# A change to a kernel

A Trainium2 kernel in raw Bass. Each change is traced through the code before it is run; then its result is given, and at the end why.

## The inputs

The reference program's inputs, by name, type and shape:

~~~text
x: float32 [8, 128, 128]
cond_1024: float32 [8, 128]
ctx_1024: float32 [8, 120, 128]
L0_xcond_w_ada: float32 [128, 1152]
L0_xcond_b_ada: float32 [1152]
L0_xcond_w_qkv: float32 [128, 384]
L0_xcond_b_qkv: float32 [384]
L0_xcond_w_so: float32 [128, 128]
L0_xcond_b_so: float32 [128]
L0_xcond_w_q: float32 [128, 128]
L0_xcond_b_q: float32 [128]
L0_xcond_w_kv: float32 [128, 256]
L0_xcond_b_kv: float32 [256]
L0_xcond_w_co: float32 [128, 128]
L0_xcond_b_co: float32 [128]
L0_xcond_w_m1: float32 [128, 1024]
L0_xcond_b_m1: float32 [1024]
L0_xcond_w_m2: float32 [512, 128]
L0_xcond_b_m2: float32 [128]
L1_xcond_W_mod: float32 [128, 768]
L1_xcond_b_mod: float32 [768]
L1_xcond_W_qkv: float32 [128, 384]
L1_xcond_b_qkv: float32 [384]
L1_xcond_W_proj: float32 [128, 128]
L1_xcond_b_proj: float32 [128]
L1_xcond_W_qc: float32 [128, 128]
L1_xcond_b_qc: float32 [128]
L1_xcond_W_kvc: float32 [128, 256]
L1_xcond_b_kvc: float32 [256]
L1_xcond_W_cproj: float32 [128, 128]
L1_xcond_b_cproj: float32 [128]
L1_xcond_W_mlp1: float32 [128, 512]
L1_xcond_b_mlp1: float32 [512]
L1_xcond_W_mlp2: float32 [512, 128]
L1_xcond_b_mlp2: float32 [128]
L2_xcond_Wq: float32 [128, 128]
L2_xcond_bq: float32 [128]
L2_xcond_Wkv: float32 [128, 256]
L2_xcond_bkv: float32 [256]
L2_xcond_Wp: float32 [128, 128]
L2_xcond_bp: float32 [128]
L2_xcond_Wss_q: float32 [128, 256]
L2_xcond_bss_q: float32 [256]
L2_xcond_Wss_kv: float32 [128, 256]
L2_xcond_bss_kv: float32 [256]
L3_xcond_ln1_w: float32 [256, 128]
L3_xcond_ln1_b: float32 [256]
L3_xcond_ln2_w: float32 [256, 128]
L3_xcond_ln2_b: float32 [256]
L3_xcond_ln3_w: float32 [256, 128]
L3_xcond_ln3_b: float32 [256]
L3_xcond_qkv_w: float32 [384, 128]
L3_xcond_sa_out_w: float32 [128, 128]
L3_xcond_q_w: float32 [128, 128]
L3_xcond_k_w: float32 [128, 128]
L3_xcond_v_w: float32 [128, 128]
L3_xcond_ca_out_w: float32 [128, 128]
L3_xcond_ffn_w1: float32 [512, 128]
L3_xcond_ffn_b1: float32 [512]
L3_xcond_ffn_w2: float32 [128, 512]
L3_xcond_ffn_b2: float32 [128]
~~~

## The kernel

This version passes the check below. Parts that the changes do not touch are left out, as marked.

~~~python
from contextlib import ExitStack
import numpy as np
import concourse.bass as bass
from concourse import mybir
F32 = mybir.dt.float32
BF16 = mybir.dt.bfloat16
ALU = mybir.AluOpType
ACT = mybir.ActivationFunctionType
AX = mybir.AxisListType.X
B, L, C, LC = 8, 128, 128, 120
H = 16
D = C // H
G = 4
J = H // G
SHIFT = 32
HID = 512
CH = HID // C
SCALE = float(D) ** -0.5
S = H // 2
R = 2 * D
PARTS = 3
Q_SLOTS = [(0, 3, 2), (0, 2, 1)]
K_SLOTS = [(0, 1, 3), (1, 1, 3), (2, 1, 2)]
TAKEN = -3.0e38
MODS = ["L0a", "L0c", "L0m", "L1a", "L1m", "L2q", "L2kv", "L31", "L32", "L33"]
GATED = 5
NMOD = len(MODS)
NVEC = 2 * NMOD + GATED
FIRST = [0, NMOD, 2 * NMOD]
VECS = FIRST + [v for v in range(NVEC) if v not in FIRST]
class Blk:
    def __init__(self, kind, name, mod=None, eps=1e-6, windows=1, ctx=None, rope=False, bias=True, gate=None, act=None):
        self.kind, self.name, self.mod, self.eps, self.windows = kind, name, mod, eps, windows
        self.ctx, self.rope, self.bias, self.gate, self.act = ctx, rope, bias, gate, act
        self.attn = kind != "mlp"
        self.keys = LC if ctx is not None else L
BLOCKS = [
    Blk("soft", "sa0", mod=0, windows=2, gate=0),
    Blk("topk", "xa0", mod=1, ctx=0, gate=1),
    Blk("mlp", "ml0", mod=2, gate=2, act=ACT.Silu),
    Blk("soft", "sa1", mod=3, gate=3),
    Blk("soft", "xa1", ctx=1),
    Blk("mlp", "ml1", mod=4, gate=4, act=ACT.Gelu_apprx_tanh),
    Blk("soft", "xa2", mod=5, eps=1e-5, ctx=2),
    Blk("soft", "sa3", mod=7, eps=1e-5, rope=True, bias=False),
    Blk("soft", "xa3", mod=8, eps=1e-5, ctx=0, rope=True, bias=False),
    Blk("mlp", "ml3", mod=9, eps=1e-5, act=ACT.Gelu),
]
NBLK = len(BLOCKS)
FIRST_MLP = [k.attn for k in BLOCKS].index(False)
BIASED = [n for n, k in enumerate(BLOCKS) if k.bias and k.attn]
WCOL = {}
# ... lines 53 to 59 left out
WTOT = _at
WSPLIT = [WCOL["xa0", "q"], WCOL["ml0", "w1"], WCOL["sa1", "q"], WCOL["xa2", "q"], WTOT]
BCOL = {}
# ... lines 63 to 69 left out
BTOT = _at
CCOL = {"ident": 0, "headmask": 128, "sel": 130, "cos": 146, "sin": 274, "cosc": 402, "sinc": 522}
CTOT = 642
def build(nc, x, cond_t, ctx_n, ctx_t, wmod, bmod, wts, bias, consts, out, scratch):
    with ExitStack() as ctx:
        def sb(name, shape, dt=F32):
            return ctx.enter_context(nc.sbuf_tensor(name, shape, dt))
        def sem(name):
            return ctx.enter_context(nc.semaphore(name))
        def sems(name, n=G):
            return [sem(f"{name}{i}") for i in range(n)]
        bank_a = [ctx.enter_context(nc.psum_tensor(f"bank_a{i}", [128, 512], F32)) for i in range(2)]
        bank_b = [ctx.enter_context(nc.psum_tensor(f"bank_b{i}", [128, 512], F32)) for i in range(2)]
        bank_o = ctx.enter_context(nc.psum_tensor("bank_o", [128, 512], F32))
        bank_p = ctx.enter_context(nc.psum_tensor("bank_p", [128, 512], F32))
        bank_f = ctx.enter_context(nc.psum_tensor("bank_f", [128, 512], F32))
        bank_m = ctx.enter_context(nc.psum_tensor("bank_m", [128, 512], F32))
# ... lines 87 to 133 left out
        rec = sb("rec", [128, H])
# ... lines 135 to 161 left out
        t8_done, tmr_done, t16_done, s3_done, mask_done, p_done = (
            sems("t8_done"), sems("tmr_done"), sems("t16_done"), sems("s3_done"), sems("mask_done"), sems("p_done"))
        b_done, pt_done, pv_done = sems("b_done"), sems("pt_done"), sems("pv_done", G - 1)
        o_done, o_free = sem("o_done"), sem("o_free")
        otn_done, rec_done, on_done, ont_done, ontc_done = (
            sem("otn_done"), sem("rec_done"), sem("on_done"), sem("ont_done"), sem("ontc_done"))
# ... lines 168 to 170 left out
        def before(n, *kinds):
            return B * sum(k.kind in kinds for k in BLOCKS[:n])
        def all_(n):
            return B * n
        def xadd_(n):
            return all_(n) + 1
        def attn_(n):
            return before(n, "soft", "topk")
        def soft_(n):
            return before(n, "soft")
        def topk_(n):
            return before(n, "topk")
        def mlp_(n):
            return before(n, "mlp")
        def cross_(n):
            return B * sum(k.ctx is not None for k in BLOCKS[:n])
        def rope_(n):
            return B * sum(k.rope for k in BLOCKS[:n])
        class At:
            def __init__(self, eng, n, c, i=None, held=None):
                self.eng, self.n, self.c, self.i, self.held = eng, n, c, i, held
                self.k, self.u = BLOCKS[n], c % 2
            def value(self, scale, add):
                if self.i is None:
                    return scale * self.c + add
                key = (scale, scale * self.c + add)
                if key not in self.held:
                    self.held[key] = self.eng.snap(self.i * (2 * scale) + key[1])
                    self.eng.compute_val(self.held[key])
                return self.held[key]
            def span(self, width, at=0):
                return bass.ds(self.value(width, at), width)
            def one(self, at):
                return bass.ds(self.value(1, at), 1)
            def wait(self, semaphore, base, back=0, carry=None):
                count = self.count(base, back)
                if carry and self.i is not None:
                    self.eng.wait_ge(*carry)
                self.wait_count(semaphore, count)
            def count(self, base, back=0):
                return self.value(1, base + 1 - back)
            def wait_count(self, semaphore, count):
                if self.i is not None or count > 0:
                    self.eng.wait_ge(semaphore, count)
            def wait_dma(self, semaphores, base, dmas, back=0):
                self.wait_count(semaphores[self.u], self.count_dma(base, dmas, back))
            def count_dma(self, base, dmas, back=0):
                unit = 16 * dmas
                return self.value(unit // 2, unit * (base // 2 + 1 - back // 2) - unit // 2 * self.u)
            @property
            def first(self):
                return self.i is None and self.c == 0
        def pipeline(eng, step, extra=None):
            def fixed(n, c):
                n, c = n + c // B, c % B
                return At(eng, n, c) if 0 <= n < NBLK else None
            near = (-1, 0, 1, 2, 3)
            def one(n, c):
                step(*(fixed(n, c + d) for d in near))
                if extra:
                    extra(n, c)
# ... lines 232 to 242 left out
        def w(k, what, n=C, at=0):
            c = WCOL[k.name, what] + at
            return w_sb[:, c:c + n]
        def bcol(k, what, at=0):
            c = BCOL[k.name, what] + at
            return b_sb[:, c:c + 1]
        def heads4(ap, n):
            return ap.rearrange("p (j n) -> p j n", n=n)
        def part(t, i):
            return t[:].rearrange("f (q p t) -> f q p t", q=2, p=PARTS)[:, :, i, :]
        def both(t):
            return t[:].rearrange("f (q t) -> f q t", q=2)
# ... lines 255 to 334 left out
            def rstd_of(a):
                u = a.u
                a.wait(aggr_done, all_(a.n), carry=(pads_made, 1))
                a.wait(xn_done, all_(a.n), 2, carry=(pads_made, 1))
                nc.gpsimd.tensor_scalar(vareps[:, u:u + 1], mv[:, 2 * u + 1:2 * u + 2], a.k.eps, None, ALU.add).then_inc(eps_done, 1)
                a.wait(eps_done, all_(a.n))
                nc.gpsimd.tensor_tensor(rstd[:, u:u + 1], vareps[:, u:u + 1], half_neg[:, 0:1], ALU.pow).then_inc(rstd_done, 1)
            def context_of(a):
                if a.k.ctx is None:
                    return
                if a.k.ctx and a.first:
                    pool.wait_ge(c_out, 10)
                if a.k.ctx == 0 and a.first:
                    pool.wait_ge(ctx_in, 32)
                a.wait(proj_done, all_(a.n), 2)
                nc.gpsimd.tensor_copy(cslot[a.u][:], ctx_sb[a.k.ctx][:, a.span(LC)]).then_inc(ctx_copied, 1)
            def low_part(a):
                if not a.k.attn:
                    return
                u = a.u
                a.wait(pm_done, attn_(a.n))
                nc.gpsimd.tensor_tensor(part(parts[u], 2), both(pres[u]), part(parts[u], 1), ALU.subtract).then_inc(parts_done, 1)
            def keep_top(a):
                if a.k.kind != "topk":
                    return
                for g in range(G):
                    cols = slice(g * J * LC, (g + 1) * J * LC)
                    a.wait(s3_done[g], topk_(a.n), carry=(pads_made, 1))
                    nc.gpsimd.tensor_scalar(s3[:, cols], s3[:, cols], TAKEN, None, ALU.is_le).then_inc(mask_done[g], 1)
                    a.wait(mask_done[g], topk_(a.n))
                    a.wait(a_free[g], attn_(a.n))
                    a.wait(b_done[g], attn_(a.n), 1)
                    nc.gpsimd.tensor_tensor(pn[:, cols], ex[:, cols], s3[:, cols], ALU.mult).then_inc(p_done[g], 1)
            def step(done, now, nxt, aft, far):
                rope = aft is not None and aft.k.rope
                if aft is not None and not rope:
                    low_part(aft)
                if far is not None:
                    rstd_of(far)
                if rope:
                    low_part(aft)
                if far is not None:
                    context_of(far)
                if nxt is not None:
                    keep_top(nxt)
            pipeline(pool, step, lambda n, c: context((0, 5, 6, 7).index(c)) if n == 0 and c >= 0 else None)
        @block.scalar
        def _(sc):
# ... lines 383 to 389 left out
            def context():
                for i in range(2):
                    sc.wait_ge(c_tr, i + 1)
                    nc.scalar.activation(ctx_sb[1][:, i * 4 * LC:(i + 1) * 4 * LC], bank_m[:, 0:4 * LC], ACT.Copy).then_inc(c_out, 1)
                kv = MODS.index("L2kv")
                for b in range(B):
                    if b % 4 == 0:
                        sc.wait_ge(c_tr, 3 + b // 4)
                    nc.scalar.activation(
                        ctx_sb[2][:, b * LC:(b + 1) * LC], bank_m[:, b % 4 * LC:(b % 4 + 1) * LC], ACT.Identity,
                        bias=mods[:, (NMOD + kv) * B + b:(NMOD + kv) * B + b + 1],
                        scale=mods[:, kv * B + b:kv * B + b + 1]).then_inc(c_out, 1)
            def modulate(a):
                a.wait(xnt_done, all_(a.n))
                a.wait(proj_done, all_(a.n), 2)
                if a.k.mod is None:
                    nc.scalar.activation(ht[a.u][:], bank_p[:, 0:L], ACT.Copy).then_inc(ht_done, 1)
                else:
                    nc.scalar.activation(ht[a.u][:], bank_p[:, 0:L], ACT.Identity, bias=mods[:, a.one((NMOD + a.k.mod) * B)],
                                         scale=mods[:, a.one(a.k.mod * B)]).then_inc(ht_done, 1)
            def qk_out(a):
                if not a.k.attn or a.k.rope:
                    return
                u, n, k = a.u, a.k.keys, a.k
                a.wait(qkp_done, attn_(a.n))
                a.wait(parts_done, attn_(a.n), 2)
                if a.first and a.n == 0:
                    sc.wait_ge(pads_made, 1)
                nc.scalar.activation(qk[u][:, 0:L], bank_p[:, 0:L], ACT.Identity, bias=bcol(k, "q"))
                nc.scalar.activation(qk[u][:, L:L + n], bank_p[:, L:L + n], ACT.Identity, bias=bcol(k, "k")).then_inc(qk_done, 1)
            def high_part(a):
                if not a.k.attn:
                    return
                u, base = a.u, attn_(a.n)
                a.wait(qk_done, base)
                a.wait_dma(parts_out, base, 1, 2)
                nc.scalar.activation(part(parts[u], 0), both(qk[u]), ACT.Copy).then_inc(ph_done, 1)
            def v_out(a):
# ... lines 428 to 430 left out
                a.wait(proj_done, all_(a.n))
                a.wait(o_done, all_(a.n), 2)
                for wd in range(k.windows):
                    rows = slice(64 * wd, 64 * wd + 64) if k.windows == 2 else slice(0, n)
                    dst = vwin[wd][u] if k.windows == 2 else vpad[u]
                    for j in range(J):
                        last = nc.scalar.activation(
# ... lines 438 to 440 left out
            def maxima_out(a):
                if a.k.kind != "soft":
                    return
                a.wait(mpt_done, soft_(a.n))
                a.wait(b_done[G - 1], attn_(a.n), 1)
                nc.scalar.activation(mt[0:3 * H, :], bank_m[0:3 * H, 0:L // 2].bitcast(BF16), ACT.Copy).then_inc(mt_done, 1)
            def weights_out(a, g):
                a.wait(b_done[g], attn_(a.n))
                if g == 1:
                    a.wait(o_done, all_(a.n), 1)
                else:
                    a.wait(pv_done[g - 2 if g else 2], attn_(a.n), 0 if g else 1)
                if a.k.kind == "soft":
                    n, q = (128, 64) if a.k.windows == 2 else (a.k.keys, L)
                    nc.scalar.activation(pt[g % 2][0:n, 0:J * q], bank_b[g % 2][0:n, 0:J * q], ACT.Exp, scale=SCALE).then_inc(pt_done[g], 1)
                else:
                    nc.scalar.activation(pt[g % 2][0:LC, :], bank_b[g % 2][0:LC, :], ACT.Copy).then_inc(pt_done[g], 1)
            def top_exp(a, g):
                a.wait(tmr_done[g], topk_(a.n))
                a.wait(p_done[g], topk_(a.n), 1)
                for j in range(J):
                    h = g * J + j
                    last = nc.scalar.activation(ex[:, h * LC:(h + 1) * LC], bank_a[g % 2][:, j * LC:(j + 1) * LC], ACT.Exp,
                                                bias=nbias[:, h:h + 1], scale=SCALE)
                last.then_inc(a_free[g], 1)
            def hidden_out(a):
                if a.k.attn:
                    return
                u, k = a.u, a.k
                a.wait(proj_done, all_(a.n))
                a.wait(o_done, all_(a.n), 2)
                for c in range(CH):
                    last = nc.scalar.activation(act[u][:, c * L:(c + 1) * L], bank_b[u][:, c * L:(c + 1) * L], k.act, bias=bcol(k, "b1", c))
                last.then_inc(act_done, 1)
            def gated(a, dst, src):
                k = a.k
                if k.gate is not None:
                    return nc.scalar.activation(dst, src, ACT.Identity, bias=gbias[:, a.one(k.gate * B)],
                                                scale=mods[:, a.one((2 * NMOD + k.gate) * B)])
                if k.bias:
                    return nc.scalar.activation(dst, src, ACT.Identity, bias=bprime[:, a.n:a.n + 1])
                return nc.scalar.activation(dst, src, ACT.Copy)
            def result_out(a):
                a.wait(o_done, all_(a.n))
                if a.k.attn:
                    a.wait(otn_done, attn_(a.n), 1)
                    nc.scalar.activation(ot[:], bank_o[:, 0:2 * L], ACT.Copy).then_inc(o_free, 1)
                else:
                    a.wait(yb_done, all_(a.n), 1)
                    gated(a, yt[:], bank_o[:, 0:L]).then_inc(o_free, 1)
            def heads_out(a):
                if not a.k.attn:
                    return
                a.wait(ont_done, attn_(a.n))
                nc.scalar.activation(ont[:], bank_f[:, 0:L], ACT.Copy).then_inc(ontc_done, 1)
            def branch_out(a):
                if not a.k.attn:
                    return
                a.wait(y_done, attn_(a.n))
                gated(a, yt[:], bank_f[:, 0:L]).then_inc(yt_done, 1)
# ... lines 501 to 550 left out
        def _(ve):
# ... lines 552 to 562 left out
            def add_biases(bank, lo, hi):
                return nc.vector.tensor_tensor(
                    mods[:, lo * B:hi * B].rearrange("p (v b) -> p v b", b=B), bank[:, lo * B:hi * B].rearrange("p (v b) -> p v b", b=B),
                    bmod_sb[:, lo:hi, None].broadcast_to([128, hi - lo, B]), ALU.add)
# ... lines 567 to 574 left out
            def other_modulations():
                ve.wait_ge(mods_mm, 2)
                for lo, hi in ((1, NMOD), (NMOD + 1, 2 * NMOD), (2 * NMOD + 1, NVEC)):
                    last = add_biases(bank_o, lo, hi)
                last.then_inc(mods_add, 1)
                ve.wait_ge(mods_add, 2)
                nc.vector.tensor_scalar(mods[:, B:NMOD * B], mods[:, B:NMOD * B], 1.0, None, ALU.add).then_inc(mods_made, 1)
            def stats(a):
                u = a.u
                if a.n:
                    a.wait(xadd_done, xadd_(a.n - 1))
                a.wait(rstd_done, all_(a.n), 2)
                nc.vector.bn_stats(stat[:, 6 * u:6 * u + 6], x_sb[:, a.span(C)]).then_inc(st_done, 1)
                a.wait(st_done, all_(a.n), carry=(x_in, 32))
                nc.vector.bn_aggr(mv[:, 2 * u:2 * u + 2], stat[:, 6 * u:6 * u + 6]).then_inc(aggr_done, 1)
            def normalise(a):
                u = a.u
                a.wait(rstd_done, all_(a.n))
                a.wait(xnt_done, all_(a.n), 2)
                nc.vector.tensor_scalar(xn[u][:], x_sb[:, a.span(C)], mv[:, 2 * u:2 * u + 1], rstd[:, u:u + 1],
                                        ALU.subtract, ALU.mult).then_inc(xn_done, 1)
# ... lines 596 to 609 left out
            def rotate_sum(a):
                if not (a.k.attn and a.k.rope):
                    return
                n, base = L + a.k.keys, rope_(a.n)
                a.wait(ropec_done, base)
                a.wait(ropes_done, base)
                a.wait(parts_done, attn_(a.n), 2)
                nc.vector.tensor_tensor(qk[a.u][:, 0:n], ropec[:, 0:n], ropes[:, 0:n], ALU.add).then_inc(qk_done, 1)
            def split_qk(a):
                if not a.k.attn:
                    return
                u, base = a.u, attn_(a.n)
                a.wait(ph_done, base)
                a.wait(parts_done, base, 2)
                nc.vector.tensor_tensor(both(pres[u]), both(qk[u]), part(parts[u], 0), ALU.subtract).then_inc(pr_done, 1)
                a.wait(pr_done, base)
                nc.vector.tensor_copy(part(parts[u], 1), both(pres[u])).then_inc(pm_done, 1)
            def spread(a):
                if not a.k.attn:
                    return
                u = a.u
                a.wait_dma(q_in, attn_(a.n), len(Q_SLOTS))
                a.wait(b_done[G - 1], attn_(a.n), 2)
                for j in range(2):
                    last = nc.vector.tensor_scalar(qbd[u][:, j * S * L:(j + 1) * S * L], qst[u][:], headmask[j], None, ALU.mult)
                last.then_inc(qbd_done, 1)
            def maximum(a, g):
                n = L // a.k.windows if a.k.ctx is None else LC
                a.wait(a_done[g], attn_(a.n))
                a.wait(mparts_done, soft_(a.n), 1)
                nc.vector.tensor_reduce(nmax[:, g * J:(g + 1) * J], heads4(bank_a[g % 2][:, 0:J * n], n), AX, ALU.max,
                                        negate=True).then_inc(a_free[g], 1)
            def split(a):
                base = soft_(a.n)
                for g in range(G):
                    a.wait(a_free[g], attn_(a.n))
                a.wait(mpt_done, base, 1)
                nc.vector.tensor_copy(mparts[:, 0:H], nmax[:]).then_inc(m1_done, 1)
                a.wait(m1_done, base)
                nc.vector.tensor_tensor(mres[:], nmax[:], mparts[:, 0:H], ALU.subtract).then_inc(r1_done, 1)
                a.wait(r1_done, base)
                nc.vector.tensor_copy(mparts[:, H:2 * H], mres[:]).then_inc(m2_done, 1)
                a.wait(m2_done, base)
                nc.vector.tensor_tensor(mparts[:, 2 * H:3 * H], mres[:], mparts[:, H:2 * H], ALU.subtract).then_inc(mparts_done, 1)
            def take_top(a, g):
                base = topk_(a.n)
                heads = range(g * J, (g + 1) * J)
                a.wait(a_done[g], attn_(a.n), carry=(x_in, 32))
                a.wait(p_done[g], base, 1, carry=(x_in, 32))
                for h in heads:
                    last = nc.vector.max(top[:, 16 * h:16 * h + 8], bank_a[g % 2][:, h % J * LC:(h % J + 1) * LC])
                last.then_inc(t8_done[g], 1)
                a.wait(t8_done[g], base)
                nc.vector.tensor_scalar(nbias[:, g * J:(g + 1) * J], top[:].rearrange("p (h e) -> p h e", e=16)[:, g * J:(g + 1) * J, 0],
                                        -SCALE, None, ALU.mult)
                for h in heads:
                    last = nc.vector.match_replace(s3[:, h * LC:(h + 1) * LC], top[:, 16 * h:16 * h + 8],
                                                   bank_a[g % 2][:, h % J * LC:(h % J + 1) * LC], TAKEN)
                last.then_inc(tmr_done[g], 1)
                a.wait(tmr_done[g], base, carry=(x_in, 32))
                for h in heads:
                    last = nc.vector.max(top[:, 16 * h + 8:16 * h + 16], s3[:, h * LC:(h + 1) * LC])
                last.then_inc(t16_done[g], 1)
                a.wait(t16_done[g], base, carry=(x_in, 32))
                for h in heads:
                    last = nc.vector.match_replace(s3[:, h * LC:(h + 1) * LC], top[:, 16 * h + 8:16 * h + 16],
                                                   s3[:, h * LC:(h + 1) * LC], TAKEN)
                last.then_inc(s3_done[g], 1)
            def row_stage(a, g):
                if a.k.kind == "soft":
                    maximum(a, g)
                elif a.k.kind == "topk":
                    take_top(a, g)
            def divide(a):
                if not a.k.attn:
                    return
                a.wait(otn_done, attn_(a.n))
                f = bank_f[:, 0:4 * 64].rearrange("p (g r) -> p g r", g=G)
                nc.vector.reciprocal(rec[:].rearrange("p (g j) -> p g j", g=G), f[:, :, 32:36]).then_inc(rec_done, 1)
                a.wait(rec_done, attn_(a.n))
                nc.vector.tensor_tensor(
                    on[:].rearrange("p (g j d) -> p g j d", g=G, j=J), f[:, :, 0:32].rearrange("p g (j d) -> p g j d", d=D),
                    rec[:].rearrange("p (g j) -> p g j", g=G)[:, :, :, None].broadcast_to([128, G, J, D]), ALU.mult).then_inc(on_done, 1)
            def add(a):
                a.wait(yb_done, all_(a.n))
                nc.vector.tensor_tensor(x_sb[:, a.span(C)], x_sb[:, a.span(C)], bank_f[:, 0:C], ALU.add).then_inc(xadd_done, 1)
            def hidden_gate(a):
                if a.k.attn or a.k.act != ACT.Silu:
                    return
                u = a.u
                a.wait(act_done, mlp_(a.n))
                for c in range(CH):
                    last = nc.vector.scalar_tensor_tensor(
                        out=hid[u][:, c * L:(c + 1) * L], in0=bank_a[u][:, c * L:(c + 1) * L], scalar=bcol(a.k, "b1", CH + c),
                        in1=act[u][:, c * L:(c + 1) * L], op0=ALU.add, op1=ALU.mult)
                last.then_inc(hid_done, 1)
            def attention_biases():
                ve.wait_ge(bp_mm, 1)
                for i, n in enumerate(BIASED):
                    nc.vector.tensor_tensor(bprime[:, n:n + 1], bank_f[:, i:i + 1], bcol(BLOCKS[n], "o"), ALU.add)
                for n, k in enumerate(BLOCKS):
                    if not k.attn:
                        last = nc.vector.tensor_copy(bprime[:, n:n + 1], bcol(k, "b2"))
                last.then_inc(bp_made, 1)
                ve.wait_ge(bp_made, 1)
                for n, k in enumerate(BLOCKS):
                    if k.gate is not None:
                        gate = mods[:, (2 * NMOD + k.gate) * B:(2 * NMOD + k.gate + 1) * B]
                        last = nc.vector.tensor_scalar(gbias[:, k.gate * B:(k.gate + 1) * B], gate, bprime[:, n:n + 1], None, ALU.mult)
                last.then_inc(gb_made, 1)
            def step(done, now, nxt, aft, far):
                if now is not None and now.first and now.n == 0:
                    attention_biases()
                rope = aft is not None and aft.k.rope
                if aft is not None:
                    if rope:
                        rotate(aft)
                    else:
                        split_qk(aft)
                if far is not None:
                    stats(far)
                if rope:
                    rotate_sum(aft)
                if done is not None:
                    divide(done)
                if nxt is not None:
                    spread(nxt)
                if rope:
                    split_qk(aft)
                if nxt is not None:
                    row_stage(nxt, 0)
                if far is not None:
                    normalise(far)
                if nxt is not None:
                    row_stage(nxt, 1)
                soft = nxt is not None and nxt.k.kind == "soft"
                if done is not None and not soft:
                    add(done)
                if nxt is not None:
                    row_stage(nxt, 2)
                    row_stage(nxt, 3)
                    hidden_gate(nxt)
                if soft:
                    split(nxt)
                    if done is not None:
                        add(done)
            pipeline(ve, step, lambda n, c: other_modulations() if (n, c) == (0, -2) else None)
        @block.tensor
        def _(pe):
            def modulations(vecs, bank):
                for v in vecs:
                    m = v % NMOD if v < 2 * NMOD else v - 2 * NMOD
                    src = cond_sb if MODS[m].startswith("L3") else scond_sb
                    at = VECS.index(v) * C
                    last = nc.tensor.matmul(bank[:, v * B:(v + 1) * B], wmod_sb[:, at:at + C], src[:], start=True, stop=True)
                last.then_inc(mods_mm, 1)
            pe.wait_ge(wmod_in[0], 16)
            pe.wait_ge(silu_c, 1)
            modulations(FIRST, bank_p)
            pe.wait_ge(w_in[0], 16)
            pe.wait_ge(mods_made, 1)
            pe.wait_ge(consts_made, 1)
            def other_modulations():
                pe.wait_ge(wmod_in[1], 16)
                modulations(VECS[len(FIRST):], bank_o)
            def context():
                n = FIRST_MLP
                pe.wait_ge(v_done, attn_(n))
                pe.wait_ge(mt_done, soft_(n))
                for i in range(4):
                    pe.wait_ge(c_norm, i + 1)
                    if i:
                        pe.wait_ge(c_out, (0, 1, 2, 6)[i])
                    for r in range(4):
                        at = (4 * i + r) * C
                        last = nc.tensor.transpose(bank_m[:, r * LC:(r + 1) * LC], cnorm[:, at:at + C], c_sb[0:LC, 0:LC])
                    last.then_inc(c_tr, 1)
            def rest_of_setup():
                for s in w_in[1:]:
                    pe.wait_ge(s, 16)
                pe.wait_ge(mods_made, 2)
                for i, n in enumerate(BIASED):
                    last = nc.tensor.matmul(bank_f[:, i:i + 1], w(BLOCKS[n], "o"), bcol(BLOCKS[n], "v"), start=True, stop=True)
                last.then_inc(bp_mm, 1)
                pe.wait_ge(bp_made, 1)
            def transpose_x(a):
                a.wait(xn_done, all_(a.n))
                a.wait(ht_done, all_(a.n), 1)
                if a.first:
                    if a.n and BLOCKS[a.n - 1].attn:
                        pe.wait_ge(qk_done, attn_(a.n))
                elif a.k.attn:
                    a.wait(qk_done, attn_(a.n), 1)
                nc.tensor.transpose(bank_p[:, 0:L], xn[a.u][:], ident).then_inc(xnt_done, 1)
            def project_qk(a):
                if not a.k.attn:
                    return
                u, k, n = a.u, a.k, a.k.keys
                a.wait(ht_done, all_(a.n))
                if k.ctx is not None:
                    a.wait(ctx_copied, cross_(a.n))
                src = cslot[u][:, 0:n] if k.ctx is not None else ht[u][:]
                last = nc.tensor.matmul(bank_p[:, 0:L], w(k, "q"), ht[u][:], start=True, stop=True)
                last = nc.tensor.matmul(bank_p[:, L:L + n], w(k, "k"), src, start=True, stop=True)
                if k.rope:
                    nc.tensor.matmul(bank_p[:, 256:256 + L], w(k, "qr"), ht[u][:], start=True, stop=True)
                    last = nc.tensor.matmul(bank_p[:, 384:384 + n], w(k, "kr"), src, start=True, stop=True)
                last.then_inc(qkp_done, 1)
            def project_v(a):
                if not a.k.attn:
                    return
                u, k, n = a.u, a.k, a.k.keys
                src = cslot[u][:, 0:n] if k.ctx is not None else ht[u][:]
                a.wait(v_done, attn_(a.n), 1)
                if a.first:
                    if a.n == FIRST_MLP + 1:
                        pe.wait_ge(c_out, 10)
                    if a.n:
                        pe.wait_ge(mt_done, soft_(a.n))
                elif k.kind == "soft":
                    a.wait(mt_done, soft_(a.n), 1)
                nc.tensor.matmul(bank_m[0:n, 128:256], src, w(k, "v"), start=True, stop=True).then_inc(proj_done, 1)
            def scores_by_row(a, g):
                u, k = a.u, a.k
                nw = k.windows
                n = L // nw if k.ctx is None else LC
                if g == 0:
                    a.wait(qbd_done, attn_(a.n))
                    a.wait_dma(k_in, attn_(a.n), len(K_SLOTS))
                if a.first and g == 0 and a.n and BLOCKS[a.n - 1].act == ACT.Silu:
                    pe.wait_ge(hid_done, mlp_(a.n))
                a.wait(a_free[g - 2], attn_(a.n), 0 if g >= 2 else 1)
                for wd in range(nw):
                    rows = slice(64 * wd, 64 * wd + 64) if nw == 2 else slice(0, L)
                    for j in range(J):
                        s, hj = g * 2 + j // 2, j % 2
                        last = nc.tensor.matmul(
                            bank_a[g % 2][rows, j * n:(j + 1) * n], qbd[u][:, (hj * S + s) * L + rows.start:(hj * S + s) * L + rows.stop],
                            kst[u][:, s * L + wd * n:s * L + wd * n + n], start=True, stop=True)
                last.then_inc(a_done[g], 1)
            def maxima_in(a):
                if a.k.kind != "soft":
                    return
                a.wait(mparts_done, soft_(a.n), carry=(consts_made, 1))
                a.wait(v_done, attn_(a.n), carry=(consts_made, 1))
                nc.tensor.transpose(bank_m[0:3 * H, 0:L // 2].bitcast(BF16), mparts[:], identb[:]).then_inc(mpt_done, 1)
            def scores_by_key(a, g):
                u, k = a.u, a.k
                bank = bank_b[g % 2]
                if a.first and g < 2 and a.n and not BLOCKS[a.n - 1].attn:
                    pe.wait_ge(act_done, mlp_(a.n))
                a.wait(pt_done[g - 2], attn_(a.n), 0 if g >= 2 else 1)
                if k.kind == "topk":
                    a.wait(p_done[g], topk_(a.n))
                    for j in range(J):
                        h = g * J + j
                        last = nc.tensor.transpose(bank[0:LC, j * L:(j + 1) * L], pn[:, h * LC:(h + 1) * LC], ident)
                    last.then_inc(b_done[g], 1)
                    return
                nw = k.windows
                n, q = (L // nw if k.ctx is None else LC), L // nw
                for wd in range(nw):
                    for s in (2 * g, 2 * g + 1):
                        queries = qbd[u][:].rearrange("p (j s t) -> p j s t", j=2, s=S)[:, :, s, wd * q:(wd + 1) * q]
                        at = s % 2 * 2 * q
                        nc.tensor.matmul(bank[n * wd:n * wd + n, at:at + 2 * q], kst[u][:, s * L + n * wd:s * L + n * wd + n], queries,
                                         start=s == 2 * g, stop=False, skip_group_check=True)
            def less_maxima(a, g):
                k = a.k
                if k.kind == "topk":
                    return
                nw = k.windows
                n, q = (L // nw if k.ctx is None else LC), L // nw
                if g == 0:
                    a.wait(mt_done, soft_(a.n), carry=(consts_made, 1))
                for wd in range(nw):
                    for j in range(J):
                        h = g * J + j
                        last = nc.tensor.matmul(bank_b[g % 2][n * wd:n * wd + n, j * q:(j + 1) * q], sel[:, h * 128:h * 128 + n],
                                                mt[:, wd * q:(wd + 1) * q], start=False, stop=True, skip_group_check=True)
                last.then_inc(b_done[g], 1)
            def weigh(a, g):
                u, k = a.u, a.k
                n = k.keys
                q = L // k.windows
                a.wait(pt_done[g], attn_(a.n))
                if g == 0:
                    a.wait(v_done, attn_(a.n))
                    a.wait(o_free, all_(a.n), 1)
                out_rows = slice(64 * (g % 2), 64 * (g % 2) + 64)
                for wd in range(k.windows):
                    at = g // 2 * L + wd * q
                    v = vwin[wd][u] if k.windows == 2 else vpad[u]
                    for j in range(J):
                        h = g * J + j
                        last = nc.tensor.matmul(bank_o[out_rows, at:at + q], v[0:n, h * 64:(h + 1) * 64], pt[g % 2][0:n, j * q:(j + 1) * q],
                                                start=(j == 0), stop=(j == J - 1), skip_group_check=True)
                last.then_inc(pv_done[g] if g < G - 1 else o_done, 1)
            def sums_back(a):
                if not a.k.attn:
                    return
                a.wait(o_free, all_(a.n))
                a.wait(xadd_done, xadd_(a.n), 1)
                for i in range(2):
                    last = nc.tensor.transpose(bank_f[:, i * L:(i + 1) * L], ot[:, i * L:(i + 1) * L], ident)
                last.then_inc(otn_done, 1)
            def heads_back(a):
                if not a.k.attn:
                    return
                a.wait(on_done, attn_(a.n))
                nc.tensor.transpose(bank_f[:, 0:L], on[:], ident).then_inc(ont_done, 1)
            def project_out(a):
                if not a.k.attn:
                    return
                a.wait(ontc_done, attn_(a.n))
                nc.tensor.matmul(bank_f[:, 0:L], w(a.k, "o"), ont[:], start=True, stop=True).then_inc(y_done, 1)
            def branch_back(a):
                if a.k.attn:
                    a.wait(yt_done, attn_(a.n))
                else:
                    a.wait(o_free, all_(a.n))
                    a.wait(xadd_done, xadd_(a.n), 1)
                nc.tensor.transpose(bank_f[:, 0:C], yt[:], ident).then_inc(yb_done, 1)
            def hidden(a):
                if a.k.attn:
                    return
                u, k = a.u, a.k
                a.wait(ht_done, all_(a.n))
                a.wait(act_done, mlp_(a.n), 2)
                if k.act == ACT.Silu:
                    a.wait(hid_done, mlp_(a.n), 2)
                if a.i is None and a.c < 2 and BLOCKS[a.n - 1].attn:
                    pe.wait_ge(pt_done[2 + u], attn_(a.n))
                    pe.wait_ge(a_free[2 + u], attn_(a.n))
                if k.act == ACT.Silu:
                    for c in range(CH):
                        nc.tensor.matmul(bank_a[u][:, c * L:(c + 1) * L], w(k, "w1", C, HID + c * C), ht[u][:], start=True, stop=True)
                for c in range(CH):
                    last = nc.tensor.matmul(bank_b[u][:, c * L:(c + 1) * L], w(k, "w1", C, c * C), ht[u][:], start=True, stop=True)
                last.then_inc(proj_done, 1)
            def down(a):
                u, k = a.u, a.k
                if k.act == ACT.Silu:
                    a.wait(hid_done, mlp_(a.n))
                else:
                    a.wait(act_done, mlp_(a.n))
                src = hid[u] if k.act == ACT.Silu else act[u]
                a.wait(o_free, all_(a.n), 1)
                for c in range(CH):
                    last = nc.tensor.matmul(bank_o[:, 0:L], w(k, "w2", C, c * C), src[:, c * L:(c + 1) * L], start=(c == 0), stop=(c == CH - 1))
                last.then_inc(o_done, 1)
            def step(done, now, nxt, aft, far):
                attn = now is not None and now.k.attn
                rows = nxt is not None and nxt.k.attn
                top = rows and nxt.k.kind == "topk"
                soft = rows and not top
                if now is not None and now.first and now.n == 0:
                    rest_of_setup()
                if attn and not top:
                    scores_by_key(now, 0)
                    maxima_in(now)
                if done is not None:
                    sums_back(done)
                if attn and not top:
                    scores_by_key(now, 1)
                if top:
                    scores_by_row(nxt, 0)
                    scores_by_row(nxt, 1)
                    if attn:
                        scores_by_key(now, 0)
                        scores_by_key(now, 1)
                        maxima_in(now)
                if attn:
                    less_maxima(now, 0)
                if nxt is not None:
                    project_v(nxt)
                if attn:
                    less_maxima(now, 1)
                if attn:
                    weigh(now, 0)
                elif now is not None:
                    down(now)
                if soft:
                    scores_by_row(nxt, 0)
                if done is not None:
                    heads_back(done)
                if soft:
                    scores_by_row(nxt, 1)
                if attn:
                    scores_by_key(now, 2)
                    less_maxima(now, 2)
                if attn:
                    weigh(now, 1)
                if soft:
                    scores_by_row(nxt, 2)
                if done is not None:
                    project_out(done)
                if rows and far is not None:
                    transpose_x(far)
                if attn:
                    scores_by_key(now, 3)
                if soft:
                    scores_by_row(nxt, 3)
                if attn:
                    less_maxima(now, 3)
                if top:
                    scores_by_row(nxt, 2)
                if done is not None:
                    branch_back(done)
                if rows and far is not None:
                    project_qk(far)
                if attn:
                    weigh(now, 2)
                if top:
                    scores_by_row(nxt, 3)
                if attn:
                    weigh(now, 3)
                if nxt is not None and not rows:
                    hidden(nxt)
                if far is not None and not rows:
                    transpose_x(far)
                    project_qk(far)
            def extra(n, c):
                if (n, c) == (0, -2):
                    other_modulations()
                if (n, c) == (FIRST_MLP, 0):
                    context()
            pipeline(pe, step, extra)
FEATURES = np.array([D * (2 * s + r // D) + r % D for r in range(R) for s in range(S)])
def shape_constants():
    c = np.zeros((128, CTOT), np.float32)
    p = np.arange(128)
    c[:, 0:128] = np.eye(128)
    c[p, CCOL["headmask"] + p % R // D] = 1.0
    r = np.arange(3 * H)
    c[r, CCOL["sel"] + r % H] = 1.0
    half = D // 2
    inv = (1.0 / np.float32(10000.0) ** (np.arange(half, dtype=np.float32) / np.float32(half))).astype(np.float32)
    feature = FEATURES % D
    sign = np.where(feature < half, -1.0, 1.0).astype(np.float32)[:, None]
    for cs, sn, pos in (("cos", "sin", (np.arange(L) + SHIFT) % L), ("cosc", "sinc", np.arange(LC))):
        ang = pos.astype(np.float32)[None, :] * inv[feature % half][:, None]
        c[:, CCOL[cs]:CCOL[cs] + len(pos)] = np.cos(ang)
        c[:, CCOL[sn]:CCOL[sn] + len(pos)] = np.sin(ang) * sign
    return c
def kernel(**inputs):
    import concourse.bacc as bacc
    from concourse.bass_utils import run_bass_kernel_spmd
    a = {k: np.asarray(v) for k, v in inputs.items()}
    def l0(s): return a["L0_xcond_" + s]
    def l1(s): return a["L1_xcond_" + s]
    def l2(s): return a["L2_xcond_" + s]
    def l3(s): return a["L3_xcond_" + s]
    def cut(m, i): return m[..., i * C:(i + 1) * C]
    ada, mod, l2q, l2k = (l0("w_ada"), l0("b_ada")), (l1("W_mod"), l1("b_mod")), (l2("Wss_q"), l2("bss_q")), (l2("Wss_kv"), l2("bss_kv"))
    l3n = [(l3(f"ln{i}_w").T, l3(f"ln{i}_b")) for i in (1, 2, 3)]
    scales = [(ada, 1), (ada, 4), (ada, 7), (mod, 1), (mod, 4), (l2q, 0), (l2k, 0)] + [(m, 0) for m in l3n]
    shifts = [(ada, 0), (ada, 3), (ada, 6), (mod, 0), (mod, 3), (l2q, 1), (l2k, 1)] + [(m, 1) for m in l3n]
    gates = [(ada, 2), (ada, 5), (ada, 8), (mod, 2), (mod, 5)]
    vectors = scales + shifts + gates
    wmod = np.concatenate([cut(vectors[v][0][0], vectors[v][1]) for v in VECS], axis=1)
    bmod = np.stack([cut(m[1], i) for m, i in scales + shifts + gates], axis=1)
    swap = (np.arange(C) // D) * D + (np.arange(C) + D // 2) % D
    def down(m): return m.reshape(CH, C, C).transpose(1, 0, 2).reshape(C, HID)
    def cols(v): return list(v.reshape(-1, C))
    def biases(v, n):
        return [u[FEATURES] if i < n else u for i, u in enumerate(cols(v))]
    def spread(m, n, extra=slice(None)):
        return np.concatenate([cut(m, i)[:, extra][:, FEATURES] if i < n else cut(m, i) for i in range(m.shape[1] // C)], axis=1)
    qkv3 = l3("qkv_w").T
    w = {
        "sa0": [spread(l0("w_qkv"), 2), l0("w_so")],
        "xa0": [spread(l0("w_q"), 1), spread(l0("w_kv"), 1), l0("w_co")],
        "ml0": [l0("w_m1"), down(l0("w_m2"))],
        "sa1": [spread(l1("W_qkv"), 2), l1("W_proj")],
        "xa1": [spread(l1("W_qc"), 1), spread(l1("W_kvc"), 1), l1("W_cproj")],
        "ml1": [l1("W_mlp1"), down(l1("W_mlp2"))],
        "xa2": [spread(l2("Wq"), 1), spread(l2("Wkv"), 1), l2("Wp")],
        "sa3": [spread(qkv3[:, 0:2 * C], 2), spread(qkv3[:, 0:2 * C], 2, swap), cut(qkv3, 2), l3("sa_out_w").T],
        "xa3": [spread(l3("q_w").T, 1), spread(l3("k_w").T, 1), spread(l3("q_w").T, 1, swap), spread(l3("k_w").T, 1, swap),
                l3("v_w").T, l3("ca_out_w").T],
        "ml3": [l3("ffn_w1").T, down(l3("ffn_w2").T)],
    }
    bs = {
        "sa0": biases(l0("b_qkv"), 2) + cols(l0("b_so")), "xa0": biases(l0("b_q"), 1) + biases(l0("b_kv"), 1) + cols(l0("b_co")),
        "ml0": cols(l0("b_m1")) + cols(l0("b_m2")), "sa1": biases(l1("b_qkv"), 2) + cols(l1("b_proj")),
        "xa1": biases(l1("b_qc"), 1) + biases(l1("b_kvc"), 1) + cols(l1("b_cproj")), "ml1": cols(l1("b_mlp1")) + cols(l1("b_mlp2")),
        "xa2": biases(l2("bq"), 1) + biases(l2("bkv"), 1) + cols(l2("bp")), "sa3": [], "xa3": [],
        "ml3": cols(l3("ffn_b1")) + cols(l3("ffn_b2")),
    }
    ctx = a["ctx_1024"]
    arrays = {
        "x": a["x"], "cond_t": a["cond_1024"].T, "ctx_n": ctx, "ctx_t": ctx.transpose(2, 0, 1).reshape(C, B * LC),
        "wmod": wmod, "bmod": bmod, "wts": np.concatenate([m for k in BLOCKS for m in w[k.name]], axis=1),
        "bias": np.stack([v for k in BLOCKS for v in bs[k.name]], axis=1), "consts": shape_constants(),
    }
    arrays = {f"in_{k}": np.ascontiguousarray(v) for k, v in arrays.items()}
    nc = bacc.Bacc("TRN2", target_bir_lowering=False, num_devices=1)
    args = [nc.dram_tensor(k, v.shape, mybir.dt.from_np(v.dtype), kind="ExternalInput").ap() for k, v in arrays.items()]
    args.append(nc.dram_tensor("out_0", (B, L, C), F32, kind="ExternalOutput").ap())
    args.append(nc.dram_tensor("scratch", (2, 2, PARTS, C, L), BF16, kind="Internal").ap())
    build(nc, *args)
    r = run_bass_kernel_spmd(nc, [arrays], core_ids=[0])
    return r.results[0]["out_0"]
~~~

## The check

Each version is built for the chip and then run in the instruction-level simulator with its race detector on. The run must end, and the outputs must be finite and agree with the reference within bounds. A version can fail by a data race, a semaphore race, a deadlock, NaN or inf, wrong values, a read of memory that it has not written, or a refusal by the build. The simulator fills memory that was never written with NaN and refuses most reads of bytes that still belong to an earlier tile.

## Change 1, to the kernel above

~~~diff
--- before.py
+++ after.py
@@ -888,23 +888,25 @@
                         last = nc.tensor.matmul(bank_b[g % 2][n * wd:n * wd + n, j * q:(j + 1) * q], sel[:, h * 128:h * 128 + n],
                                                 mt[:, wd * q:(wd + 1) * q], start=False, stop=True, skip_group_check=True)
                 last.then_inc(b_done[g], 1)
-            def weigh(a, g):
+            def weigh(a, g, heads=range(J)):
                 u, k = a.u, a.k
                 n = k.keys
                 q = L // k.windows
-                a.wait(pt_done[g], attn_(a.n))
-                if g == 0:
+                if heads[0] == 0:
+                    a.wait(pt_done[g], attn_(a.n))
+                if g == 0 and heads[0] == 0:
                     a.wait(v_done, attn_(a.n))
                     a.wait(o_free, all_(a.n), 1)
                 out_rows = slice(64 * (g % 2), 64 * (g % 2) + 64)
                 for wd in range(k.windows):
                     at = g // 2 * L + wd * q
                     v = vwin[wd][u] if k.windows == 2 else vpad[u]
-                    for j in range(J):
+                    for j in heads:
                         h = g * J + j
                         last = nc.tensor.matmul(bank_o[out_rows, at:at + q], v[0:n, h * 64:(h + 1) * 64], pt[g % 2][0:n, j * q:(j + 1) * q],
                                                 start=(j == 0), stop=(j == J - 1), skip_group_check=True)
-                last.then_inc(pv_done[g] if g < G - 1 else o_done, 1)
+                if heads[-1] == J - 1:
+                    last.then_inc(pv_done[g] if g < G - 1 else o_done, 1)
             def sums_back(a):
                 if not a.k.attn:
                     return
@@ -985,11 +987,15 @@
                     project_v(nxt)
                 if attn:
                     less_maxima(now, 1)
-                if attn:
+                if attn and soft:
+                    weigh(now, 0, (0, 1))
+                    scores_by_row(nxt, 0)
+                    weigh(now, 0, (2, 3))
+                elif attn:
                     weigh(now, 0)
                 elif now is not None:
                     down(now)
-                if soft:
+                if soft and not attn:
                     scores_by_row(nxt, 0)
                 if done is not None:
                     heads_back(done)
~~~

### Trace

1. The diff, hunk by hunk.
 - `weigh` gains `heads=range(J)`. The `pt_done[g]` wait now runs only when `heads[0] == 0`. The `v_done` and `o_free` waits need `g == 0 and heads[0] == 0`.
 - The inner loop becomes `for j in heads`, and the window loop stays outside it. The flags remain `start=(j == 0)`, `stop=(j == J - 1)`. Buffers touched: `bank_o`, `vwin`/`vpad`, `pt[g % 2]`.
 - The increment of `pv_done[g]`/`o_done` runs only when `heads[-1] == J - 1`.
 - In `step`, when `attn and soft`, the order becomes `weigh(now, 0, (0, 1))`, `scores_by_row(nxt, 0)`, `weigh(now, 0, (2, 3))`. The old `scores_by_row(nxt, 0)` is kept for `soft and not attn`.

2. Do the counts of instructions and increments still match?
 - `weigh(now, 0, (0, 1))` has `heads[-1] = 1`, so it gives no increment. `(2, 3)` has `heads[-1] = 3` and gives one `pv_done[0]`. The default `range(4)` gives first 0 and last 3, so groups 1, 2 and 3 behave as before.
 - `scores_by_row(nxt, 0)` is issued once for `soft`: in the new branch if `attn`, otherwise in the later one. For `top` it stays where it was. One `a_done[0]` increment per step remains.

3. Are the dropped waits covered for the second half? The `(0, 1)` call on the same TensorE queue already waited for `pt_done[0]`, `v_done` and `o_free`, and the second call follows in the same stream. The writer of the next `pt[0]` is `weights_out(a, 2)`, which waits `pv_done[0]`. That increment now sits on the last matmul of `(2, 3)`, and matmuls complete in program order. `pt[0]` is therefore still held through head 3.

4. Can the later `pv_done[0]` close a cycle?
 - `scores_by_row(nxt, 0)` waits `qbd_done`, `k_in` and `a_free[2]` with back 1.
 - The consumer of the delayed increment, `weights_out(now, 2)`, also waits `b_done[2]`. That is produced by `scores_by_key(now, 2)` and `less_maxima(now, 2)`, which came after `scores_by_row(nxt, 0)` in both versions.
 - Anything on ScalarE behind that instruction was therefore already unavailable to `scores_by_row(nxt, 0)` before the change. `weights_out(now, 1)` needs `b_done[1]`, already issued, and an older `o_done`. The ScalarE step order is left out, but this argument does not need it. No new cycle appears.

5. Does the inserted score work collide with the open sum? It writes `bank_a[0]`, while the sum lives in `bank_o`. `bank_a[0]`'s reuse is guarded by `a_free[2]` of the previous item, which comes after `a_free[0]` on the same in-order VectorE for soft work. `qbd` and `kst` are only read. ScalarE's read of `bank_o` waits for `o_done`, which follows group 3. No bank conflict comes from this.

6. Does the open accumulation survive? First the single-window case (`sa1`, `xa1`, `xa2`, `sa3`, `xa3`).
 - Group 0 writes `bank_o[0:64, 0:128]`. Head 0 starts and head 1 adds; then come the `bank_a` matmuls; then heads 2 and 3 add.
 - No `start=True` matmul reaches `bank_o` between them. The bits stay set and the sum is complete.

7. Now the two-window case. `sa0` has `windows=2`, so `q = 64`, and group 0 uses rows 0:64 with `at` = 0 for window 0 and 64 for window 1. Before the change the order was:
 - window 0: j=0 start, j=1, 2, 3 add;
 - window 1: j=0 start, j=1, 2, 3 add.
 The second start clears bits only after window 0 is complete, so no data is lost.

8. After the change, the order in `bank_o[0:64, ...]` is:
 - window 0, columns 0:64: j=0 `start=True`, j=1 adds, leaving V0+V1;
 - window 1, columns 64:128: j=0 `start=True`, j=1 adds;
 - `scores_by_row(nxt, 0)` into `bank_a[0]`;
 - window 0, columns 0:64: j=2 `start=False`, j=3 `start=False`;
 - window 1: j=2, j=3 `start=False`.
 The question is what window 1's j=0 does to window 0's bits. The Trainium skill's PSUM page says that a starting matmul clears written-bits over the whole 2 KiB bank in each quadrant it writes, not merely over its own columns. Both windows use quadrants 0 and 1 of the same bank, so the bits of columns 0:64 are clear when j=2 arrives. j=2 then overwrites V0+V1, and j=3 adds. Window 0 ends as V2+V3.

9. Does the checked machine behave that way? The passing `scores_by_key` shows it. For s = 2g it starts on columns 0:2q; for s = 2g+1 it writes columns 2q:4q with `start=False`. `bank_b` is reused for every g and item, so the second half would add to old scores unless the first start cleared bits over the whole bank. The clearing is therefore real for this kernel. `skip_group_check=True` also removes the check of interleaved groups for these matmuls.

10. When is the split reached with `sa0`? It needs `now` attention and `nxt` soft. With `now` = sa0 item 0 and `nxt` = sa0 item 1, both hold, so the fault is met on the first item and on each later `sa0` item whose `nxt` is also `sa0`. The last has `nxt` = xa0, kind topk, and takes the plain `weigh(now, 0)`. The loop code in `pipeline` is partly left out, but the same step body serves it.

11. What is lost numerically? `divide` reads `f[:, :, 32:36]` as the four softmax denominators of a group and 0:32 as four heads of 8 features. Each head owns 8 feature rows and one sum row of the 64, and the four matmuls are added together. For those sums to be separate in the passing code, the 64-column V block of head 2 or 3 must be zero in the rows of heads 0 and 1. `v_out` and the pad setup are partly left out, but this follows from the summing and from `divide`.

12. After the overwrite, rows 0:16 and rows 32, 33 of window 0 are zero. `result_out` copies them, `sums_back` transposes them, and `nc.vector.reciprocal` takes 1/0 = inf for heads 0 and 1 on the first 64 tokens. If the run goes on past the inf, the `ALU.mult` then forms 0 × inf = NaN in `on`. `heads_back` and `project_out` would then carry it on, and `add` would put it into `x_sb`. The result is not finite, rather than merely off by an amount.

13. Weighing: semaphore order, bank use and liveness closed in steps 2 to 5. The certain fault is step 8, independent of schedule because TensorE runs its matmuls in program order. The lost denominators turn it into inf and NaN before any comparison of finite values. The forecast is NaN or inf, with finite wrong values the alternative only if the hidden pads hold something other than zero.

Verdict before the run: it produces NaN or inf (chance of passing: 3 in 100).

### Result

The version produced NaN or inf.

~~~text
NonfiniteError: rec has 1024 nonfinite elements, 6.25%
~~~

## Trying a fix

Step 8 found it: window 1's `start=(j == 0)` erases window 0's open sum. The 6.25% for `rec` matches step 12's 2 of 16 heads on 64 of 128 tokens; 1024 exceeds one write's 128, unexplained. The repair needs one start per group, before both windows.

~~~diff
--- before.py
+++ after.py
@@ -905,5 +905,5 @@
                         h = g * J + j
                         last = nc.tensor.matmul(bank_o[out_rows, at:at + q], v[0:n, h * 64:(h + 1) * 64], pt[g % 2][0:n, j * q:(j + 1) * q],
-                                                start=(j == 0), stop=(j == J - 1), skip_group_check=True)
+                                                start=(wd == 0 and j == 0), stop=(j == J - 1), skip_group_check=True)
                 if heads[-1] == J - 1:
                     last.then_inc(pv_done[g] if g < G - 1 else o_done, 1)
~~~

Window 0's first matmul clears the bits of both windows' columns; window 1's first matmul then overwrites old data, and every later head adds. Groups 0 and 2 share rows but follow one another, as do 1 and 3, so their starts cut no open sum. `scores_by_key` already relies on this idiom in a passing run. Counts and waits are unchanged. The remaining risk is a second fault that the inf hid, such as a rejection of the interleaved stops. Chance of passing: 93 in 100.

The patched version passed the check.

The run confirms that the single start per group passes with the split kept for every block; it was not run on a chip. The patch cures the fault and gives up neither an overlap nor a part of the change. "erases window 0's open sum" is inexact: window 1's start clears bits, and window 0's j=2 overwrites the data.

## Why change 1 failed

The rule that decides the case is on the Trainium skill's PSUM page: a matmul with the start flag clears written-bits, not data, over the whole 2 KiB bank in the quadrants it writes. The same start flags stand in the passing kernel, where all four heads of window 0 finish before window 1 starts. By the skill page a chip would lose the partial sums too (not run).

The trace in hindsight. The forecast was right. Step 8 decided it, applying the bank-wide clear to the new window and head order, with step 7 showing why the old order was safe. The eightfold count stays unexplained. Steps 11 and 12 rested on the left-out `v_out` and pad setup for the zeros; the nonfinite `rec` supports that inference. Step 10 leaned on the partly left-out `pipeline`; step 4 did not need the left-out ScalarE order. The pass of the patched version, which keeps the split for one and two windows, supports steps 2 to 6 in the checker.

To carry over. When an accumulation group is split so that other groups come between its matmuls, list every start flag issued into the same bank and quadrants in the gap, even one at disjoint columns. Where a window loop sits inside the split call, unroll it in the new order.
